# A change to a kernel

A Trainium2 kernel in raw Bass for eight cores. Each change is traced through the code before it is run; then its result is given, and at the end why.

## The inputs

From the reference program:

~~~python
kernel_name = 'mk_macaron_d1_jaxref_1024_57b0de'
~~~

The reference program's inputs, by name, type and shape, before any split over the cores:

~~~text
L0_attn_x: float32 [16, 2048, 1024]
L0_attn_mix_k: float32 [1, 1, 1024]
L0_attn_mix_v: float32 [1, 1, 1024]
L0_attn_mix_r: float32 [1, 1, 1024]
L0_attn_Wk: float32 [1024, 1024]
L0_attn_Wv: float32 [1024, 1024]
L0_attn_Wr: float32 [1024, 1024]
L0_attn_Wo: float32 [1024, 1024]
L0_attn_time_decay: float32 [16]
L0_attn_time_first: float32 [16]
L0_ffn_W_r: float32 [1024, 1024]
L0_ffn_W_k: float32 [1024, 1024]
L0_ffn_W_v: float32 [1024, 1024]
L0_ffn_mu_r: float32 [1024]
L0_ffn_mu_k: float32 [1024]
~~~

## The kernel

This version passes the check below.

~~~python
import contextlib
import numpy as np
import ml_dtypes
import concourse.bass as bass
import concourse.mybir as mybir
from concourse.bass_utils import run_bass_kernel_spmd
F32 = mybir.dt.float32
BF16 = mybir.dt.bfloat16
AF = mybir.ActivationFunctionType
ALU = mybir.AluOpType
NCORES = 8
SEQ = 2048
C = 1024
H = 16
ROWS = 2 * SEQ
BLK = 512
NBLK = SEQ // BLK
NPH = 6 * NBLK
WNAMES = ["fwkt", "fwrt", "fwvt", "wkt", "wvt", "wrt", "wot"]
MNAMES = ["mukt", "murt", "mxkt", "mxvt", "mxrt"]
RING = 6
LEAD = 16
PET = 3
def seq_of(p):
    return p % 2
def is_attn(p):
    return p % 6 in (2, 3)
def block_of(p):
    return p // 6
def ffn_no(p):
    return sum(not is_attn(q) for q in range(p))
def attn_no(p):
    return sum(is_attn(q) for q in range(p))
def n_mix(p):
    return 3 if is_attn(p) else 2
def mix_no(p):
    return sum(n_mix(q) for q in range(p))
def n_fill(p):
    return 32 if is_attn(p) else 24
def fill_no(p):
    return sum(n_fill(q) for q in range(p))
def n_early(p):
    return 2 if p < NPH and not is_attn(p - 1) else 0
def vr_fill():
    order = ["r0", "r1"]
    for j in range(8):
        order.append(f"v{j}")
        if j < 6:
            order.append(f"r{j + 2}")
    return order
VR = vr_fill()
def from_load(p):
    return p % 6 < 2
def _build_nc():
    nc = bass.Bass("TRN2", target_bir_lowering=False)
    x_d = nc.dram_tensor("x", [ROWS, C], F32, kind="ExternalInput").ap()
    out_d = nc.dram_tensor("out", [ROWS, C], F32, kind="ExternalOutput").ap()
    w_d = {n: nc.dram_tensor(n, [128, 8 * C], F32, kind="ExternalInput").ap()
           for n in WNAMES}
    idf_d = nc.dram_tensor("idf", [128, 128], BF16, kind="ExternalInput").ap()
    two_d = nc.dram_tensor("two", [128, 128], F32, kind="ExternalInput").ap()
    sml_d = nc.dram_tensor("sml", [128, 43], F32, kind="ExternalInput").ap()
    es = contextlib.ExitStack()
    sb = lambda name, shape, dt: es.enter_context(nc.sbuf_tensor(name, shape, dt))
    ps = lambda name, shape, dt: es.enter_context(nc.psum_tensor(name, shape, dt))
    sem = lambda name: es.enter_context(nc.semaphore(name))
    w_sb = {n: sb(n + "_s", [128, 8 * C], BF16) for n in WNAMES}
    w3 = {n: w_sb[n][:].rearrange("p (cc d) -> p cc d", cc=8) for n in WNAMES}
    R = [sb(f"R{s}", [128, 4 * C], F32) for s in range(2)]
    X = [sb(f"X{k}", [128, 8 * BLK], BF16) for k in range(3)]
    zfm = [sb(f"zfm{s}", [128, 8 * (LEAD + BLK)], BF16) for s in range(2)]
    z3 = [zfm[s][:].rearrange("p (cc t) -> p cc t", cc=8) for s in range(2)]
    ztm = [sb(f"ztm{k}", [128, C], BF16) for k in range(2)]
    E = sb("E", [128, 8 * BLK], F32)
    Eb = E[:].bitcast(BF16)
    S = sb("S", [128, BLK + 1], F32)
    two = sb("two_s", [128, 128], F32)
    sml = sb("sml_s", [128, 43], F32)
    small = sb("small", [128, 125], F32)
    omu = small[:, 0:40]
    dec = small[:, 40:43]
    st = [small[:, 43 + 12 * k:55 + 12 * k] for k in range(4)]
    mv = [small[:, 91 + 2 * k:93 + 2 * k] for k in range(4)]
    rn = [small[:, 99 + 2 * k:101 + 2 * k] for k in range(4)]
    scar = [small[:, 107 + 9 * s:116 + 9 * s] for s in range(2)]
    idb = w_sb["wot"][:, 0:128]
    G = [ps(f"G{k}", [128, 2 * BLK], F32) for k in range(RING // 2)]
    Tp = ps("Tp", [128, C], BF16)
    D = ps("D", [128, BLK], F32)
    ew = dec[:, 1:2]
    eu = dec[:, 2:3]
    def mu_ap(p, m, cc):
        k = 8 * (2 + m if is_attn(p) else m) + cc
        return sml[:, k:k + 1]
    def omu_ap(p, m, cc):
        k = 8 * (2 + m if is_attn(p) else m) + cc
        return omu[:, k:k + 1]
    def ek(j):
        return E[:, BLK * j:BLK * (j + 1)]
    def gj(j):
        return Eb[:, 2 * BLK * j:2 * BLK * j + BLK]
    def ka(j):
        return Eb[:, BLK * j:BLK * (j + 1)]
    def th(t):
        o = 4 * BLK + C * (t % 2)
        return E[:, o:o + C]
    def bank(f):
        o = BLK * (f % 2)
        return G[(f % RING) // 2][:, o:o + BLK]
    def banks(f):
        return G[(f % RING) // 2][:]
    def rtile(p, t):
        return R[seq_of(p)][:, C * t:C * (t + 1)]
    def slot_no(p, m):
        return (mix_no(p) + m + attn_no(p)) % 3
    def xslot(p, m):
        return X[slot_no(p, m)][:].rearrange("p (cc t) -> p cc t", cc=8)
    def gate(p, j):
        o = BLK * (j % 3)
        return X[slot_no(p, 0)][:].bitcast(F32)[:, o:o + BLK]
    def rden_of(p):
        return X[slot_no(p, 0)][:].bitcast(F32)[:, 3 * BLK:4 * BLK]
    def vbank(p, j):
        return bank(fill_no(p) + 8 + VR.index(f"v{j}"))
    def rbank(p, j):
        return bank(fill_no(p) + 8 + VR.index(f"r{j}"))
    sW = {n: [sem(f"w_{n}{k}") for k in range(8)] for n in WNAMES}
    sC = sem("consts")
    sLoad = [[sem(f"load{s}{t}") for t in range(4)] for s in range(2)]
    sStore = [[sem(f"store{s}{t}") for t in range(4)] for s in range(2)]
    sPro = sem("prologue_v")
    sDec = sem("decay")
    sT = sem("z_transposed")
    sTd = [sem("z_transposed_even"), sem("z_transposed_odd")]
    sK = sem("k_chunk")
    sR = sem("ffn_r_tile")
    sV = sem("ffn_v_tile")
    sAv = sem("attn_v_chunk")
    sAr = sem("attn_r_chunk")
    sDm = sem("den_matmul")
    sO = sem("attn_o_tile")
    aK = sem("k_evicted")
    aTf = sem("ffn_tanh")
    aTa = sem("attn_tanh")
    aD = sem("den_reciprocal")
    aN = sem("z_normed")
    aEv = sem("z_evicted")
    aZ = sem("z_before")
    aM = sem("mu_z")
    vKa = sem("ka_squared")
    vU = sem("ffn_gated")
    vR = sem("residual")
    vB = sem("bn_stats")
    vS = sem("mean_var")
    vX = sem("mixed")
    vE = sem("ek_sum")
    vDs = sem("den_steps")
    vEv = sem("ekv")
    vSc = sem("scanned")
    vNu = sem("num")
    vG = sem("g")
    gP = sem("rstd_steps")
    gR = sem("rstd")
    gOne = sem("tanh_and_one")
    gQ = sem("gate_over_den")
    def emptied():
        out = []
        for p in range(NPH):
            fi, ai = ffn_no(p), attn_no(p)
            out += [(aK, 8 * p + j + 1) for j in range(8)]
            if is_attn(p):
                for name in VR:
                    j = int(name[1])
                    out.append((vG if name[0] == "v" else aTa, 8 * ai + j + 1))
                for t in range(4):
                    out += [(vR, 4 * p + t + 1)] * 2
            else:
                for t in range(4):
                    out += [(aTf, 4 * fi + t + 1)] * 2
                    out += [(vU, 4 * fi + t + 1)] * 2
        return out
    EMPTIED = emptied()
    def used():
        out, last = {}, {}
        for p in range(NPH):
            fi, ai = ffn_no(p), attn_no(p)
            if is_attn(p):
                by = [(vG, 8 * ai + 8), (sAv, 8 * ai + 8), (sAr, 8 * ai + 8)]
            else:
                by = [(sK, 8 * p + 8), (sR, 4 * fi + 4)]
            for m in range(n_mix(p)):
                out[p, m] = last.get(slot_no(p, m))
                last[slot_no(p, m)] = by[m]
        return out
    USED = used()
    def tensor_program(t_):
        def bank_free(f):
            if f >= RING:
                t_.wait_ge(*EMPTIED[f - RING])
        def transposes(p, t):
            n = 4 * p + t
            t_.wait_ge(aN, n + 1)
            if n > 0:
                t_.wait_ge(aEv, n)
            z = ztm[n % 2]
            last = None
            for cc in range(8):
                last = t_.transpose(Tp[:, cc * 128:(cc + 1) * 128],
                                    z[:, cc * 128:(cc + 1) * 128], idb)
            last.then_inc(sT, 1)
        def weight_ready(p, name, k):
            if p in (0, 2):
                t_.wait_ge(sW[name][k], 16)
        def chunk(p, m, name, j, f):
            x = xslot(p, m)
            bank_free(f)
            weight_ready(p, name, j)
            last = None
            for cc in range(8):
                if j == 0:
                    t_.wait_ge(vX, 8 * (mix_no(p) + m) + cc + 1)
                last = t_.matmul(bank(f), w3[name][:, j, 128 * cc:128 * (cc + 1)],
                                 x[:, cc, :], start=cc == 0, stop=cc == 7)
            return last
        def token_tile(p, t, f, lhs, name):
            bank_free(f)
            bank_free(f + 1)
            last = None
            for cc in range(8):
                if t == 0:
                    weight_ready(p, name, cc)
                a = lhs(cc)
                t_.matmul(bank(f), a, w3[name][:, cc, 0:512],
                          start=cc == 0, stop=cc == 7)
                last = t_.matmul(bank(f + 1), a, w3[name][:, cc, 512:1024],
                                 start=cc == 0, stop=cc == 7)
            return last
        def k_stage(p, name):
            f0 = fill_no(p)
            for j in range(8):
                chunk(p, 0, name, j, f0 + j).then_inc(sK, 1)
                if j % 2 == 1 and 0 < p < PET - 1:
                    transposes(p + 1, j // 2)
        def ffn(p):
            f0, fi = fill_no(p) + 8, ffn_no(p)
            k_stage(p, "fwkt")
            t_.wait_ge(vX, 8 * (mix_no(p) + 2))
            x = xslot(p, 1)
            for t in range(4):
                c = slice(128 * t, 128 * (t + 1))
                token_tile(p, t, f0 + 4 * t, lambda cc: x[:, cc, c],
                           "fwrt").then_inc(sR, 1)
                if t == 0:
                    if p == 0:
                        for u in range(4):
                            transposes(1, u)
                    t_.wait_ge(vKa, 8 * fi + 8)
                token_tile(p, t, f0 + 4 * t + 2, lambda cc: ka(cc)[:, c],
                           "fwvt").then_inc(sV, 1)
        def attn(p):
            f0, ai = fill_no(p) + 8, attn_no(p)
            def o_pair(f, t, cc):
                a = gj(cc)[:, 128 * t:128 * (t + 1)]
                t_.matmul(bank(f), a, w3["wot"][:, cc, 0:512],
                          start=cc == 0, stop=cc == 7)
                return t_.matmul(bank(f + 1), a, w3["wot"][:, cc, 512:1024],
                                 start=cc == 0, stop=cc == 7)
            k_stage(p, "wkt")
            for i, name in enumerate(VR):
                j = int(name[1])
                if name[0] == "v":
                    chunk(p, 1, "wvt", j, f0 + i).then_inc(sAv, 1)
                else:
                    chunk(p, 2, "wrt", j, f0 + i).then_inc(sAr, 1)
                if i == 0:
                    t_.wait_ge(vE, 7 * (ai + 1))
                    if ai > 0:
                        t_.wait_ge(vDs, 3 * ai)
                    t_.matmul(D[:], two[:], S[:, 0:BLK], start=True,
                              stop=True).then_inc(sDm, 1)
            for ccs in (range(0, 6), range(6, 8)):
                for t in range(2):
                    f = f0 + 16 + 2 * t
                    if ccs[0] == 0:
                        bank_free(f)
                        bank_free(f + 1)
                    for cc in ccs:
                        weight_ready(p, "wot", cc)
                        t_.wait_ge(vG, 8 * ai + cc + 1)
                        last = o_pair(f, t, cc)
                    if ccs[-1] == 7:
                        last.then_inc(sO, 1)
            for t in range(2, 4):
                f = f0 + 16 + 2 * t
                bank_free(f)
                bank_free(f + 1)
                for cc in range(8):
                    last = o_pair(f, t, cc)
                last.then_inc(sO, 1)
        t_.wait_ge(sC, 16 * 3)
        for t in range(4):
            transposes(0, t)
        for p in range(NPH):
            if is_attn(p):
                attn(p)
            else:
                ffn(p)
    def vector_program(v):
        v.wait_ge(sC, 16 * 3)
        v.tensor_scalar(omu, sml[:, 0:40], -1.0, 1.0, ALU.mult, ALU.add)
        for s in range(2):
            v.memset(z3[s][:, :, 0:LEAD], 0.0)
        v.memset(small[:, 107:125], 0.0)
        v.drain().then_inc(sPro, 1)
        def stats(p, t):
            if p >= NPH:
                return
            n = 4 * p + t
            if from_load(p):
                v.wait_ge(sLoad[seq_of(p)][t], 16 * (block_of(p) + 1))
            else:
                v.wait_ge(vR, 4 * (p - 2) + t + 1)
            r = rtile(p, t)
            if n >= 4:
                v.wait_ge(vS, n - 3)
                v.wait_ge(gR, n - 3)
            v.bn_stats(st[n % 4][:, 0:6], r[:, 0:512])
            v.bn_stats(st[n % 4][:, 6:12], r[:, 512:1024]).then_inc(vB, 1)
            v.wait_ge(vB, n + 1)
            v.bn_aggr(mv[n % 4], st[n % 4]).then_inc(vS, 1)
        def mix(p, m, cc):
            if p >= NPH:
                return
            k = 8 * (mix_no(p) + m) + cc
            v.wait_ge(aM, k + 1)
            x = xslot(p, m)[:, cc, :]
            v.scalar_tensor_tensor(x, z3[seq_of(p)][:, cc,
                                                    LEAD - 1:LEAD + BLK - 1],
                                   omu_ap(p, m, cc), x, ALU.mult,
                                   ALU.add).then_inc(vX, 1)
        def late_mixes(p):
            return p > 0 and is_attn(p - 1)
        def ffn(p):
            fi, q, nx = ffn_no(p), p + 1, p + 2
            f0 = fill_no(p) + 8
            for j in range(8):
                v.wait_ge(aK, 8 * p + j + 1)
                v.tensor_mul(ka(j), ka(j), ka(j)).then_inc(vKa, 1)
                if p == 0 and j < 4:
                    stats(1, j)
                if late_mixes(p) and j < 4:
                    mix(p, 1, 4 + j)
                if j == 4 and from_load(q) and q > 1 and q < NPH:
                    stats(q, 3)
            for cc in range(8):
                mix(q, 0, cc)
            for t in range(4):
                v.wait_ge(sV, 4 * fi + t + 1)
                v.wait_ge(aTf, 4 * fi + t + 1)
                v.scalar_tensor_tensor(th(t), th(t), 1.0,
                                       banks(f0 + 4 * t + 2), ALU.add,
                                       ALU.mult).then_inc(vU, 1)
                mix(q, 1, 2 * t)
                v.wait_ge(vU, 4 * fi + t + 1)
                v.scalar_tensor_tensor(rtile(p, t), th(t), 0.25, rtile(p, t),
                                       ALU.mult, ALU.add).then_inc(vR, 1)
                mix(q, 1, 2 * t + 1)
                if not from_load(nx):
                    stats(nx, t)
                elif t > 0:
                    stats(nx, t - 1)
            if from_load(nx):
                pass
        def attn(p):
            ai, q, nx, s = attn_no(p), p + 1, p + 2, seq_of(p)
            f0 = fill_no(p) + 8
            es_ = S[:, 0:BLK]
            sx = S[:, 0:BLK]
            sy = S[:, 1:BLK + 1]
            ewb = ew.broadcast_to([128, BLK])
            rden = rden_of(p)
            for j in range(8):
                v.wait_ge(aK, 8 * p + j + 1)
                if j == 1:
                    if ai > 0:
                        v.wait_ge(vNu, 8 * ai)
                    v.tensor_add(es_, ek(0), ek(1)).then_inc(vE, 1)
                if j > 1:
                    v.wait_ge(vE, 7 * ai + j - 1)
                    v.tensor_add(es_, es_, ek(j)).then_inc(vE, 1)
                mix(p, 2, j)
                if late_mixes(p) and j < 4:
                    mix(p, 1, 4 + j)
            cb = scar[s][:, 8:9]
            v.wait_ge(sDm, ai + 1)
            v.tensor_copy(S[:, 0:1], cb)
            v.tensor_tensor_scan(sy, ewb, D[:], cb, ALU.mult,
                                 ALU.add).then_inc(vDs, 1)
            if ai > 0:
                v.wait_ge(gQ, 8 * ai)
            v.tensor_scalar(rden, D[:], eu, 2e-6, ALU.mult,
                            ALU.max).then_inc(vDs, 1)
            v.wait_ge(vDs, 3 * ai + 2)
            v.tensor_copy(cb, S[:, BLK:BLK + 1])
            v.tensor_add(rden, rden, sx).then_inc(vDs, 1)
            def gated(j):
                v.wait_ge(gQ, 8 * ai + j + 1)
                v.wait_ge(vNu, 8 * ai + j + 1)
                v.tensor_mul(gj(j), vbank(p, j), gate(p, j)).then_inc(vG, 1)
            def ekv(j):
                v.wait_ge(sAv, 8 * ai + j + 1)
                v.tensor_mul(vbank(p, j), ek(j), vbank(p, j)).then_inc(vEv, 1)
            ekv(0)
            for j in range(8):
                n = vbank(p, j)
                if j > 0:
                    v.wait_ge(vNu, 8 * ai + j)
                else:
                    v.wait_ge(vDs, 3 * ai + 3)
                cj = scar[s][:, j:j + 1]
                v.tensor_copy(S[:, 0:1], cj)
                if j > 0:
                    gated(j - 1)
                v.wait_ge(vEv, 8 * ai + j + 1)
                v.tensor_tensor_scan(sy, ewb, n, cj, ALU.mult,
                                     ALU.add).then_inc(vSc, 1)
                if j < 7:
                    ekv(j + 1)
                v.wait_ge(vSc, 8 * ai + j + 1)
                v.tensor_copy(cj, S[:, BLK:BLK + 1])
                v.scalar_tensor_tensor(n, n, eu, sx, ALU.mult,
                                       ALU.add).then_inc(vNu, 1)
            gated(7)
            mix(q, 0, 0)
            mix(q, 0, 1)
            for t in range(4):
                v.wait_ge(sO, 4 * ai + t + 1)
                v.tensor_add(rtile(p, t), rtile(p, t),
                             banks(f0 + 16 + 2 * t)).then_inc(vR, 1)
                if t < 3:
                    mix(q, 0, 2 * t + 2)
                    mix(q, 0, 2 * t + 3)
                if t > 0:
                    stats(nx, t - 1)
            stats(nx, 3)
            for cc in range(4):
                mix(q, 1, cc)
        for t in range(4):
            stats(0, t)
        for m in range(2):
            for cc in range(8):
                mix(0, m, cc)
        for p in range(NPH):
            if is_attn(p):
                attn(p)
            else:
                ffn(p)
    def scalar_program(s_):
        s_.wait_ge(sC, 16 * 3)
        s_.activation(dec[:, 0:1], sml[:, 40:41], AF.Exp)
        s_.activation(dec[:, 2:3], sml[:, 41:42], AF.Exp)
        s_.drain()
        s_.activation(dec[:, 1:2], dec[:, 0:1], AF.Exp, scale=-1.0)
        s_.drain().then_inc(sDec, 1)
        s_.wait_ge(sPro, 1)
        def tile_transposed(n):
            if n < 4 * PET:
                s_.wait_ge(sT, n + 1)
            else:
                s_.wait_ge(sTd[n % 2], 16 * ((n - 4 * PET) // 2 + 1))
        def norm(p, t):
            if p >= NPH:
                return
            n = 4 * p + t
            s_.wait_ge(gR, n + 1)
            if n >= 2:
                tile_transposed(n - 2)
            s_.activation(ztm[n % 2][:], rtile(p, t), AF.Identity,
                          bias=rn[n % 4][:, 1:2],
                          scale=rn[n % 4][:, 0:1]).then_inc(aN, 1)
        def evict_z(p, t):
            n = 4 * p + t
            if t == 0 and p >= 2:
                s_.wait_ge(vX, 8 * mix_no(p - 1))
                s_.wait_ge(aM, 8 * mix_no(p - 1))
                s_.wait_ge(aZ, 2 * p - 2)
            tile_transposed(n)
            s_.copy(z3[seq_of(p)][:, :,
                                  LEAD + 128 * t:LEAD + 128 * (t + 1)],
                    Tp[:].rearrange("p (cc t) -> p cc t",
                                    cc=8)).then_inc(aEv, 1)
        def column_before(p):
            if p >= NPH:
                return
            z = z3[seq_of(p)]
            k = (p % 6) // 2
            if p >= 2:
                s_.wait_ge(vX, 8 * mix_no(p - 1))
                s_.wait_ge(aZ, 2 * p - 2)
            s_.copy(z[:, :, LEAD - 1:LEAD], z[:, :, k:k + 1]).then_inc(aZ, 1)
        def column_kept(p):
            z = z3[seq_of(p)]
            k = (p % 6) // 2
            if p < PET:
                s_.wait_ge(aEv, 4 * p + 4)
            else:
                tile_transposed(4 * p + 2)
                tile_transposed(4 * p + 3)
            s_.wait_ge(aZ, 2 * p + 1)
            s_.copy(z[:, :, k:k + 1],
                    z[:, :, LEAD + BLK - 1:LEAD + BLK]).then_inc(aZ, 1)
        def mu_z(p, m, cc):
            if p >= NPH:
                return
            k = mix_no(p) + m
            if cc == 0:
                if m == 0:
                    column_kept(p)
                if USED[p, m]:
                    s_.wait_ge(*USED[p, m])
            s_.activation(xslot(p, m)[:, cc, :],
                          z3[seq_of(p)][:, cc, LEAD:LEAD + BLK], AF.Identity,
                          scale=mu_ap(p, m, cc)).then_inc(aM, 1)
        def after_relu(p, j):
            q = p + 1
            if q < PET:
                if j == 1:
                    evict_z(q, 0)
                    norm(q, 2)
                elif j == 3:
                    evict_z(q, 1)
                elif j == 5:
                    evict_z(q, 2)
                elif j == 6:
                    norm(q, 3)
                    column_before(q)
                elif j == 7:
                    evict_z(q, 3)
            elif j == 1:
                norm(q, 2)
            elif j == 4:
                norm(q, 3)
            elif j == 7:
                column_before(q)
        def ffn(p):
            fi, q, nx = ffn_no(p), p + 1, p + 2
            f0 = fill_no(p)
            for j in range(8):
                s_.wait_ge(sK, 8 * p + j + 1)
                s_.activation(ka(j), bank(f0 + j), AF.Relu).then_inc(aK, 1)
                if p > 0:
                    after_relu(p, j)
            if p == 0:
                column_before(1)
                norm(1, 0)
                norm(1, 1)
                evict_z(1, 0)
                norm(1, 2)
                evict_z(1, 1)
                norm(1, 3)
                evict_z(1, 2)
                evict_z(1, 3)
            for cc in range(8):
                mu_z(q, 0, cc)
            for t in range(4):
                s_.wait_ge(sR, 4 * fi + t + 1)
                if t >= 2:
                    s_.wait_ge(vR, 4 * p + t - 1)
                elif p > 0:
                    s_.wait_ge(vR, 4 * p)
                s_.activation(th(t), banks(f0 + 8 + 4 * t), AF.Tanh,
                              scale=0.5).then_inc(aTf, 1)
                if t < 2:
                    for cc in range(4):
                        mu_z(q, 1, 4 * t + cc)
                elif t - 2 < n_early(nx):
                    norm(nx, t - 2)
        def attn(p):
            ai, q, nx = attn_no(p), p + 1, p + 2
            f0 = fill_no(p)
            rden = rden_of(p)
            mu_z(p, 2, 0)
            for j in range(8):
                s_.wait_ge(sK, 8 * p + j + 1)
                if j == 4:
                    s_.wait_ge(vR, 4 * p)
                s_.activation(ek(j), bank(f0 + j), AF.Exp).then_inc(aK, 1)
                if j < 7:
                    mu_z(p, 2, j + 1)
            for j in range(8):
                s_.wait_ge(sAr, 8 * ai + j + 1)
                if j >= 3:
                    s_.wait_ge(vG, 8 * ai + j - 2)
                s_.activation(gate(p, j), rbank(p, j), AF.Tanh,
                              scale=0.5).then_inc(aTa, 1)
                if j == 1:
                    s_.wait_ge(vDs, 3 * ai + 3)
                    s_.activation(rden, rden, AF.Ln).then_inc(aD, 1)
                    s_.wait_ge(aD, 2 * ai + 1)
                    s_.activation(rden, rden, AF.Exp,
                                  scale=-1.0).then_inc(aD, 1)
                elif j >= 2 and j < 6:
                    norm(q, j - 2)
                elif j == 6:
                    column_before(q)
            for cc in range(8):
                mu_z(q, 0, cc)
            for cc in range(4):
                mu_z(q, 1, cc)
            for t in range(n_early(nx)):
                norm(nx, t)
            for cc in range(4, 8):
                mu_z(q, 1, cc)
        column_before(0)
        norm(0, 0)
        norm(0, 1)
        evict_z(0, 0)
        norm(0, 2)
        evict_z(0, 1)
        norm(0, 3)
        evict_z(0, 2)
        evict_z(0, 3)
        for m in range(2):
            for cc in range(8):
                mu_z(0, m, cc)
        for p in range(NPH):
            if is_attn(p):
                attn(p)
            else:
                ffn(p)
    def gpsimd_program(g):
        def weight(nm, first, behind):
            for k in range(first, behind):
                c = slice(C * k, C * (k + 1))
                g.dma_start(w_sb[nm][:, c], w_d[nm][:, c]).then_inc(sW[nm][k], 16)
        def rstd(p, t):
            if p >= NPH:
                return
            n = 4 * p + t
            r, m = rn[n % 4], mv[n % 4]
            g.wait_ge(vS, n + 1)
            if n >= 4:
                g.wait_ge(aN, n - 3)
            g.tensor_scalar(r[:, 1:2], m[:, 1:2], 1.0, 1e-5, ALU.mult,
                            ALU.add).then_inc(gP, 1)
            g.wait_ge(gP, 2 * n + 1)
            g.tensor_tensor(r[:, 0:1], r[:, 1:2], sml[:, 42:43],
                            ALU.pow).then_inc(gP, 1)
            g.wait_ge(gP, 2 * n + 2)
            g.tensor_scalar(r[:, 1:2], m[:, 0:1], -1.0, r[:, 0:1], ALU.mult,
                            ALU.mult).then_inc(gR, 1)
        g.wait_ge(sLoad[0][0], 16)
        weight("fwkt", 0, 8)
        g.wait_ge(sC, 16 * 3)
        for t in range(4):
            rstd(0, t)
        weight("fwrt", 0, 8)
        weight("fwvt", 0, 8)
        for t in range(4):
            rstd(1, t)
        for nm in WNAMES[3:6]:
            weight(nm, 0, 8)
        for p in range(NPH):
            if is_attn(p):
                ai = attn_no(p)
                rden = rden_of(p)
                for j in range(8):
                    g.wait_ge(aTa, 8 * ai + j + 1)
                    g.tensor_scalar(gate(p, j), gate(p, j), 1.0, None,
                                    ALU.add).then_inc(gOne, 1)
                    if j == 0:
                        g.wait_ge(aD, 2 * (ai + 1))
                    g.wait_ge(gOne, 8 * ai + j + 1)
                    g.tensor_mul(gate(p, j), gate(p, j),
                                 rden).then_inc(gQ, 1)
            if p == 1:
                g.wait_ge(sT, 4 * PET)
                weight("wot", 0, 8)
            for t in range(4):
                rstd(p + 2, t)
    def sync_program(y):
        def rows(p, t):
            o = SEQ * seq_of(p) + BLK * block_of(p) + 128 * t
            return slice(o, o + 128)
        y.dma_start(sml[:], sml_d).then_inc(sC, 16)
        y.dma_start(idb, idf_d).then_inc(sC, 16)
        y.dma_start(two[:], two_d).then_inc(sC, 16)
        for p in range(2):
            if p == 1:
                y.wait_ge(sW["fwkt"][5], 16)
            for t in range(4):
                y.dma_start(rtile(p, t),
                            x_d[rows(p, t), :]).then_inc(sLoad[p][t], 16)
        def transposed(p, t):
            if p < PET or p >= NPH:
                return
            n = 4 * p + t
            if t == 0:
                y.wait_ge(vX, 8 * mix_no(p - 1))
                y.wait_ge(aM, 8 * mix_no(p - 1))
                y.wait_ge(aZ, 2 * p - 2)
            y.wait_ge(aN, n + 1)
            y.dma_start_transpose(
                z3[seq_of(p)][:, :, LEAD + 128 * t:LEAD + 128 * (t + 1)],
                ztm[n % 2][:]).then_inc(sTd[n % 2], 16)
        def stored(p, t):
            s, b = seq_of(p), block_of(p)
            y.wait_ge(vR, 4 * p + t + 1)
            y.dma_start(out_d[rows(p, t), :],
                        rtile(p, t)).then_inc(sStore[s][t], 16)
            if b + 1 < NBLK:
                y.wait_ge(sStore[s][t], 16 * (b + 1))
                y.dma_start(rtile(p, t),
                            x_d[rows(p + 2, t), :]).then_inc(sLoad[s][t], 16)
        for p in range(NPH):
            for t in range(n_early(p + 1), 4):
                transposed(p + 1, t)
            if p % 6 < 4:
                for t in range(n_early(p + 2)):
                    transposed(p + 2, t)
            else:
                stored(p, 0)
                stored(p, 1)
                transposed(p + 2, 0)
                stored(p, 2)
                transposed(p + 2, 1)
                stored(p, 3)
        for s in range(2):
            for t in range(4):
                y.wait_ge(sStore[s][t], 16 * NBLK)
        y.nop()
    with nc.Block() as block:
        @block.tensor
        def _(tensor):
            tensor_program(tensor)
        @block.vector
        def _(vector):
            vector_program(vector)
        @block.scalar
        def _(scalar):
            scalar_program(scalar)
        @block.sync
        def _(sync):
            sync_program(sync)
        @block.gpsimd
        def _(gpsimd):
            gpsimd_program(gpsimd)
    es.close()
    return nc
def kernel(L0_attn_x, L0_attn_mix_k, L0_attn_mix_v, L0_attn_mix_r,
           L0_attn_Wk, L0_attn_Wv, L0_attn_Wr, L0_attn_Wo,
           L0_attn_time_decay, L0_attn_time_first,
           L0_ffn_W_r, L0_ffn_W_k, L0_ffn_W_v, L0_ffn_mu_r, L0_ffn_mu_k):
    f32 = np.float32
    x = np.ascontiguousarray(np.asarray(L0_attn_x, dtype=f32))
    def rows_by_chunk(w):
        a = np.asarray(w, dtype=f32).T.reshape(8, 128, C)
        return np.ascontiguousarray(a.transpose(1, 0, 2).reshape(128, 8 * C))
    def cols_by_chunk(w):
        a = np.asarray(w, dtype=f32).T.reshape(8, 128, 8, 128)
        return np.ascontiguousarray(a.transpose(1, 2, 0, 3).reshape(128, 8 * C))
    def by_head(w):
        a = np.asarray(w, dtype=f32).reshape(128, 8, C).transpose(1, 0, 2)
        return cols_by_chunk(a.reshape(C, C))
    def rows_by_head(w):
        return np.ascontiguousarray(
            np.asarray(w, dtype=f32).T.reshape(128, 8 * C))
    weights = {
        "fwkt": cols_by_chunk(L0_ffn_W_k), "fwrt": rows_by_chunk(L0_ffn_W_r),
        "fwvt": rows_by_chunk(L0_ffn_W_v), "wkt": by_head(L0_attn_Wk),
        "wvt": by_head(L0_attn_Wv), "wrt": by_head(L0_attn_Wr),
        "wot": rows_by_head(L0_attn_Wo),
    }
    def mutile(v):
        return np.asarray(v, dtype=f32).reshape(8, 128).T
    def per_partition(v):
        return np.repeat(np.asarray(v, dtype=f32).reshape(H), 128 // H)[:, None]
    sml = np.ascontiguousarray(np.concatenate(
        [mutile(L0_ffn_mu_k), mutile(L0_ffn_mu_r), mutile(L0_attn_mix_k),
         mutile(L0_attn_mix_v), mutile(L0_attn_mix_r),
         per_partition(L0_attn_time_decay), per_partition(L0_attn_time_first),
         np.full((128, 1), -0.5, f32)], axis=1))
    head = np.arange(128) // (128 // H)
    consts = {
        "idf": np.eye(128, dtype=f32).astype(ml_dtypes.bfloat16),
        "two": np.where(head[:, None] == head[None, :], f32(2), f32(0)),
        "sml": sml,
    }
    nc = _build_nc()
    in_maps = []
    for c in range(NCORES):
        m = {"x": np.ascontiguousarray(x[2 * c:2 * c + 2].reshape(ROWS, C))}
        m.update(weights)
        m.update(consts)
        in_maps.append(m)
    res = run_bass_kernel_spmd(nc, in_maps, core_ids=list(range(NCORES)))
    out = np.stack([np.asarray(r["out"], dtype=f32) for r in res.results])
    return out.reshape(16, 2048, 1024)
~~~

## The check

Each version is built for the chip and then run in the instruction-level simulator with its race detector on. The run must end, and the outputs must be finite and agree with the reference within bounds. A version can fail by a data race, a semaphore race, a deadlock, NaN or inf, wrong values, a read of memory that it has not written, or a refusal by the build. The simulator fills memory that was never written with NaN and refuses most reads of bytes that still belong to an earlier tile. The race detector takes semaphore waits and drains, with what follows from them, as order. Queue order serves between TensorE's matmuls and transposes, except in the row-tile case below; on another engine it does not order a compute instruction's write after an earlier compute instruction's read, whatever the distance. It also counts as data races, when nothing orders them, two engines on one PSUM bank and 32-partition quadrant, reads included; two matmuls from different row tiles of one tiling mode into one bank and quadrant; and two Pool instructions in which different Q7 cores both read or both write the same 16 partitions, the cores being counted from each operand's start partition. A wait on an engine's compute instruction covers its earlier compute instructions. Most reads of SBUF or PSUM bytes last written under another tensor's name are refused, padding included.

## Change 1, to the kernel above

~~~diff
--- before.py
+++ after.py
@@ -36,19 +36,25 @@
 def mix_no(p):
     return sum(n_mix(q) for q in range(p))
 def n_fill(p):
-    return 32 if is_attn(p) else 24
+    return 30 if is_attn(p) else 24
 def fill_no(p):
     return sum(n_fill(q) for q in range(p))
 def n_early(p):
-    return 2 if p < NPH and not is_attn(p - 1) else 0
+    if p >= NPH or is_attn(p - 1):
+        return 0
+    return 1 if from_load(p) else 2
 def vr_fill():
-    order = ["r0", "r1"]
-    for j in range(8):
-        order.append(f"v{j}")
-        if j < 6:
-            order.append(f"r{j + 2}")
+    order = ["v0", "r0"]
+    for j in range(1, 8):
+        order += [f"r{j}", f"v{j}"]
     return order
 VR = vr_fill()
+def by_sums(p):
+    return p % 6 in (4, 5)
+def stat_no(p):
+    return 4 * sum(not by_sums(q) for q in range(p))
+def sum_no(p):
+    return 4 * sum(by_sums(q) for q in range(p))
 def from_load(p):
     return p % 6 < 2
 def _build_nc():
@@ -81,12 +87,14 @@
     dec = small[:, 40:43]
     st = [small[:, 43 + 12 * k:55 + 12 * k] for k in range(4)]
     mv = [small[:, 91 + 2 * k:93 + 2 * k] for k in range(4)]
+    sm = [small[:, 43 + 12 * k:46 + 12 * k] for k in range(4)]
     rn = [small[:, 99 + 2 * k:101 + 2 * k] for k in range(4)]
     scar = [small[:, 107 + 9 * s:116 + 9 * s] for s in range(2)]
     idb = w_sb["wot"][:, 0:128]
     G = [ps(f"G{k}", [128, 2 * BLK], F32) for k in range(RING // 2)]
-    Tp = ps("Tp", [128, C], BF16)
-    D = ps("D", [128, BLK], F32)
+    TD = ps("TD", [128, 2 * BLK], F32)
+    Tp = TD[:, 0:BLK].bitcast(BF16)
+    D = TD[:, BLK:2 * BLK]
     ew = dec[:, 1:2]
     eu = dec[:, 2:3]
     def mu_ap(p, m, cc):
@@ -109,6 +117,8 @@
         return G[(f % RING) // 2][:, o:o + BLK]
     def banks(f):
         return G[(f % RING) // 2][:]
+    def obanks(p, t):
+        return TD[:] if t == 0 else banks(fill_no(p) + 22 + 2 * t)
     def rtile(p, t):
         return R[seq_of(p)][:, C * t:C * (t + 1)]
     def slot_no(p, m):
@@ -146,6 +156,7 @@
     aN = sem("z_normed")
     aEv = sem("z_evicted")
     aZ = sem("z_before")
+    aSq = sem("squares_summed")
     aM = sem("mu_z")
     vKa = sem("ka_squared")
     vU = sem("ffn_gated")
@@ -160,6 +171,7 @@
     vNu = sem("num")
     vG = sem("g")
     gP = sem("rstd_steps")
+    gMn = sem("minus_mean")
     gR = sem("rstd")
     gOne = sem("tanh_and_one")
     gQ = sem("gate_over_den")
@@ -172,7 +184,7 @@
                 for name in VR:
                     j = int(name[1])
                     out.append((vG if name[0] == "v" else aTa, 8 * ai + j + 1))
-                for t in range(4):
+                for t in range(1, 4):
                     out += [(vR, 4 * p + t + 1)] * 2
             else:
                 for t in range(4):
@@ -259,12 +271,21 @@
                            "fwvt").then_inc(sV, 1)
         def attn(p):
             f0, ai = fill_no(p) + 8, attn_no(p)
-            def o_pair(f, t, cc):
+            def o_pair(t, cc):
                 a = gj(cc)[:, 128 * t:128 * (t + 1)]
-                t_.matmul(bank(f), a, w3["wot"][:, cc, 0:512],
+                o = obanks(p, t)
+                t_.matmul(o[:, 0:512], a, w3["wot"][:, cc, 0:512],
                           start=cc == 0, stop=cc == 7)
-                return t_.matmul(bank(f + 1), a, w3["wot"][:, cc, 512:1024],
+                return t_.matmul(o[:, 512:1024], a,
+                                 w3["wot"][:, cc, 512:1024],
                                  start=cc == 0, stop=cc == 7)
+            def o_banks_free(t):
+                if t == 0:
+                    t_.wait_ge(vDs, 3 * ai + 3)
+                    t_.wait_ge(aEv, 4 * PET)
+                else:
+                    bank_free(f0 + 14 + 2 * t)
+                    bank_free(f0 + 15 + 2 * t)
             k_stage(p, "wkt")
             for i, name in enumerate(VR):
                 j = int(name[1])
@@ -275,28 +296,24 @@
                 if i == 0:
                     t_.wait_ge(vE, 7 * (ai + 1))
                     if ai > 0:
-                        t_.wait_ge(vDs, 3 * ai)
+                        t_.wait_ge(vR, 4 * (p - 1 if is_attn(p - 1)
+                                            else p - 5) + 1)
                     t_.matmul(D[:], two[:], S[:, 0:BLK], start=True,
                               stop=True).then_inc(sDm, 1)
             for ccs in (range(0, 6), range(6, 8)):
-                for t in range(2):
-                    f = f0 + 16 + 2 * t
+                for t in range(3):
                     if ccs[0] == 0:
-                        bank_free(f)
-                        bank_free(f + 1)
+                        o_banks_free(t)
                     for cc in ccs:
                         weight_ready(p, "wot", cc)
                         t_.wait_ge(vG, 8 * ai + cc + 1)
-                        last = o_pair(f, t, cc)
+                        last = o_pair(t, cc)
                     if ccs[-1] == 7:
                         last.then_inc(sO, 1)
-            for t in range(2, 4):
-                f = f0 + 16 + 2 * t
-                bank_free(f)
-                bank_free(f + 1)
-                for cc in range(8):
-                    last = o_pair(f, t, cc)
-                last.then_inc(sO, 1)
+            o_banks_free(3)
+            for cc in range(8):
+                last = o_pair(3, cc)
+            last.then_inc(sO, 1)
         t_.wait_ge(sC, 16 * 3)
         for t in range(4):
             transposes(0, t)
@@ -322,11 +339,12 @@
                 v.wait_ge(vR, 4 * (p - 2) + t + 1)
             r = rtile(p, t)
             if n >= 4:
-                v.wait_ge(vS, n - 3)
+                v.wait_ge(vS, stat_no(p - 1) + t + 1 if not by_sums(p - 1)
+                          else stat_no(p - 1))
                 v.wait_ge(gR, n - 3)
             v.bn_stats(st[n % 4][:, 0:6], r[:, 0:512])
             v.bn_stats(st[n % 4][:, 6:12], r[:, 512:1024]).then_inc(vB, 1)
-            v.wait_ge(vB, n + 1)
+            v.wait_ge(vB, stat_no(p) + t + 1)
             v.bn_aggr(mv[n % 4], st[n % 4]).then_inc(vS, 1)
         def mix(p, m, cc):
             if p >= NPH:
@@ -350,27 +368,32 @@
                     stats(1, j)
                 if late_mixes(p) and j < 4:
                     mix(p, 1, 4 + j)
-                if j == 4 and from_load(q) and q > 1 and q < NPH:
-                    stats(q, 3)
-            for cc in range(8):
-                mix(q, 0, cc)
+                if j in (3, 7) and from_load(q) and q > 1:
+                    stats(q, 2 if j == 3 else 3)
+            spread = from_load(q) and q > 1
+            if not spread:
+                for cc in range(8):
+                    mix(q, 0, cc)
             for t in range(4):
                 v.wait_ge(sV, 4 * fi + t + 1)
                 v.wait_ge(aTf, 4 * fi + t + 1)
                 v.scalar_tensor_tensor(th(t), th(t), 1.0,
                                        banks(f0 + 4 * t + 2), ALU.add,
                                        ALU.mult).then_inc(vU, 1)
-                mix(q, 1, 2 * t)
+                mixes = ([(t // 2, 4 * (t % 2) + i) for i in range(4)]
+                         if spread else [(1, 2 * t), (1, 2 * t + 1)])
+                half = len(mixes) // 2
+                for m, cc in mixes[:half]:
+                    mix(q, m, cc)
                 v.wait_ge(vU, 4 * fi + t + 1)
                 v.scalar_tensor_tensor(rtile(p, t), th(t), 0.25, rtile(p, t),
                                        ALU.mult, ALU.add).then_inc(vR, 1)
-                mix(q, 1, 2 * t + 1)
+                for m, cc in mixes[half:]:
+                    mix(q, m, cc)
                 if not from_load(nx):
                     stats(nx, t)
-                elif t > 0:
-                    stats(nx, t - 1)
-            if from_load(nx):
-                pass
+                elif t >= 2:
+                    stats(nx, t - 2)
         def attn(p):
             ai, q, nx, s = attn_no(p), p + 1, p + 2, seq_of(p)
             f0 = fill_no(p) + 8
@@ -431,18 +454,17 @@
                 v.scalar_tensor_tensor(n, n, eu, sx, ALU.mult,
                                        ALU.add).then_inc(vNu, 1)
             gated(7)
-            mix(q, 0, 0)
-            mix(q, 0, 1)
+            for cc in range(6):
+                mix(q, 0, cc)
             for t in range(4):
                 v.wait_ge(sO, 4 * ai + t + 1)
-                v.tensor_add(rtile(p, t), rtile(p, t),
-                             banks(f0 + 16 + 2 * t)).then_inc(vR, 1)
-                if t < 3:
-                    mix(q, 0, 2 * t + 2)
-                    mix(q, 0, 2 * t + 3)
-                if t > 0:
-                    stats(nx, t - 1)
-            stats(nx, 3)
+                v.wait_ge(gR, 4 * (nx - 1) + t + 1)
+                v.scalar_tensor_tensor(rtile(p, t), rtile(p, t), 1.0,
+                                       obanks(p, t),
+                                       ALU.mult, ALU.add,
+                                       accum_out=sm[t][:, 0:1]).then_inc(vR, 1)
+                if t < 2:
+                    mix(q, 0, 6 + t)
             for cc in range(4):
                 mix(q, 1, cc)
         for t in range(4):
@@ -475,9 +497,21 @@
             s_.wait_ge(gR, n + 1)
             if n >= 2:
                 tile_transposed(n - 2)
+            if by_sums(p):
+                s_.wait_ge(aSq, sum_no(p) + (4 if is_attn(p - 1) else t + 1))
             s_.activation(ztm[n % 2][:], rtile(p, t), AF.Identity,
                           bias=rn[n % 4][:, 1:2],
                           scale=rn[n % 4][:, 0:1]).then_inc(aN, 1)
+        def squares(p, t):
+            if p >= NPH:
+                return
+            k, n = sum_no(p) + t, 4 * p + t
+            s_.wait_ge(gMn, k + 1)
+            tile_transposed(n - 2 if t < 2 or not is_attn(p - 1) else n - 4)
+            if k > 0:
+                s_.wait_ge(aSq, k)
+            s_.activation(ztm[n % 2][:], rtile(p, t), AF.Square, bias=sm[t][:, 1:2],
+                          accum_out=sm[t][:, 2:3]).then_inc(aSq, 1)
         def evict_z(p, t):
             n = 4 * p + t
             if t == 0 and p >= 2:
@@ -536,6 +570,24 @@
                     column_before(q)
                 elif j == 7:
                     evict_z(q, 3)
+            elif from_load(q):
+                if j == 4:
+                    norm(q, 1)
+                elif j == 7:
+                    norm(q, 2)
+                    norm(q, 3)
+                    column_before(q)
+            elif by_sums(q):
+                if j == 2:
+                    squares(q, 2)
+                elif j == 3:
+                    squares(q, 3)
+                elif j == 5:
+                    norm(q, 2)
+                elif j == 6:
+                    norm(q, 3)
+                elif j == 7:
+                    column_before(q)
             elif j == 1:
                 norm(q, 2)
             elif j == 4:
@@ -560,8 +612,10 @@
                 norm(1, 3)
                 evict_z(1, 2)
                 evict_z(1, 3)
-            for cc in range(8):
-                mu_z(q, 0, cc)
+            spread = from_load(q) and q > 1
+            if not spread:
+                for cc in range(8):
+                    mu_z(q, 0, cc)
             for t in range(4):
                 s_.wait_ge(sR, 4 * fi + t + 1)
                 if t >= 2:
@@ -570,11 +624,22 @@
                     s_.wait_ge(vR, 4 * p)
                 s_.activation(th(t), banks(f0 + 8 + 4 * t), AF.Tanh,
                               scale=0.5).then_inc(aTf, 1)
-                if t < 2:
+                if spread:
+                    if t == 0:
+                        for cc in range(8):
+                            mu_z(q, 0, cc)
+                    elif t < 3:
+                        for cc in range(4):
+                            mu_z(q, 1, 4 * t - 4 + cc)
+                    else:
+                        for u in range(n_early(nx)):
+                            norm(nx, u)
+                elif t < 2:
                     for cc in range(4):
                         mu_z(q, 1, 4 * t + cc)
-                elif t - 2 < n_early(nx):
-                    norm(nx, t - 2)
+                elif t == 3:
+                    for u in range(n_early(nx)):
+                        norm(nx, u)
         def attn(p):
             ai, q, nx = attn_no(p), p + 1, p + 2
             f0 = fill_no(p)
@@ -587,6 +652,8 @@
                 s_.activation(ek(j), bank(f0 + j), AF.Exp).then_inc(aK, 1)
                 if j < 7:
                     mu_z(p, 2, j + 1)
+                if by_sums(q) and j in (2, 5):
+                    squares(q, 2 if j == 2 else 3)
             for j in range(8):
                 s_.wait_ge(sAr, 8 * ai + j + 1)
                 if j >= 3:
@@ -607,10 +674,14 @@
                 mu_z(q, 0, cc)
             for cc in range(4):
                 mu_z(q, 1, cc)
+            squares(nx, 0)
+            for cc in range(4, 6):
+                mu_z(q, 1, cc)
+            squares(nx, 1)
+            for cc in range(6, 8):
+                mu_z(q, 1, cc)
             for t in range(n_early(nx)):
                 norm(nx, t)
-            for cc in range(4, 8):
-                mu_z(q, 1, cc)
         column_before(0)
         norm(0, 0)
         norm(0, 1)
@@ -638,17 +709,28 @@
                 return
             n = 4 * p + t
             r, m = rn[n % 4], mv[n % 4]
-            g.wait_ge(vS, n + 1)
+            if by_sums(p):
+                g.wait_ge(aSq, sum_no(p) + t + 1)
+                mean, var, by = sm[t][:, 1:2], sm[t][:, 2:3], 1.0 / C
+            else:
+                g.wait_ge(vS, stat_no(p) + t + 1)
+                mean, var, by = m[:, 0:1], m[:, 1:2], 1.0
             if n >= 4:
                 g.wait_ge(aN, n - 3)
-            g.tensor_scalar(r[:, 1:2], m[:, 1:2], 1.0, 1e-5, ALU.mult,
+            g.tensor_scalar(r[:, 1:2], var, by, 1e-5, ALU.mult,
                             ALU.add).then_inc(gP, 1)
             g.wait_ge(gP, 2 * n + 1)
             g.tensor_tensor(r[:, 0:1], r[:, 1:2], sml[:, 42:43],
                             ALU.pow).then_inc(gP, 1)
             g.wait_ge(gP, 2 * n + 2)
-            g.tensor_scalar(r[:, 1:2], m[:, 0:1], -1.0, r[:, 0:1], ALU.mult,
-                            ALU.mult).then_inc(gR, 1)
+            g.tensor_scalar(r[:, 1:2], mean, 1.0 if by_sums(p) else -1.0,
+                            r[:, 0:1], ALU.mult, ALU.mult).then_inc(gR, 1)
+        def minus_mean(p, t):
+            if p >= NPH:
+                return
+            g.wait_ge(vR, 4 * (p - 2) + t + 1)
+            g.tensor_scalar(sm[t][:, 1:2], sm[t][:, 0:1], -1.0 / C, None,
+                            ALU.mult).then_inc(gMn, 1)
         g.wait_ge(sLoad[0][0], 16)
         weight("fwkt", 0, 8)
         g.wait_ge(sC, 16 * 3)
@@ -676,8 +758,18 @@
             if p == 1:
                 g.wait_ge(sT, 4 * PET)
                 weight("wot", 0, 8)
-            for t in range(4):
-                rstd(p + 2, t)
+            if is_attn(p):
+                minus_mean(p + 2, 0)
+                minus_mean(p + 2, 1)
+                rstd(p + 2, 0)
+                minus_mean(p + 2, 2)
+                rstd(p + 2, 1)
+                minus_mean(p + 2, 3)
+                rstd(p + 2, 2)
+                rstd(p + 2, 3)
+            else:
+                for t in range(4):
+                    rstd(p + 2, t)
     def sync_program(y):
         def rows(p, t):
             o = SEQ * seq_of(p) + BLK * block_of(p) + 128 * t
@@ -719,11 +811,9 @@
                 for t in range(n_early(p + 2)):
                     transposed(p + 2, t)
             else:
-                stored(p, 0)
-                stored(p, 1)
+                for t in range(3):
+                    stored(p, t)
                 transposed(p + 2, 0)
-                stored(p, 2)
-                transposed(p + 2, 1)
                 stored(p, 3)
         for s in range(2):
             for t in range(4):
~~~

### Trace

1. The diff, hunk by hunk.
- `n_fill` for attention goes 32 to 30. `n_early` gives 1 for load phases. `vr_fill` becomes v0, r0, r1, v1, r2, v2, ..., r7, v7. `by_sums`, `stat_no`, `sum_no` are added.
- `sm` views alias the first three columns of each `st`. `TD` (4 KiB of PSUM) replaces `Tp` and `D`, now its halves. `obanks` puts output tile 0 in `TD`.
- New semaphores `aSq`, `gMn`. `EMPTIED` drops two entries per attention phase.
- Tensor `attn`: `o_pair`, `o_banks_free`, a new wait before the D matmul, and output tiles 0 to 2 split over two cc ranges.
- Vector: `stats` waits renumbered, `spread` mixes in ffn, the attention residual with `accum_out`, and reordered mixes of q.
- Scalar: `squares`, changed places for `norm` and `mu_z`.
- Pool: `rstd` has two sources; `minus_mean` is added. Sync: order of `stored` and `transposed`.

2. PSUM. `G` is 3 x 4 KiB, `TD` is 4 KiB: 16 KiB, all eight banks, as before. Halves of `TD` at 0 and 2048 bytes are separate banks. Attention fills: 8 for k, 16 for VR, 6 for output tiles 1 to 3. `fill_no(p) + 22 + 2 * t` at t=1 is f0+14+2 = f0+16, matching `o_banks_free`, which waits on f0+16 and f0+17. 30 and 24 are even, so `banks(f)` always starts on an even fill. This closes.

3. Could the new VR order deadlock over banks? Index of v0 is 0, r0 is 1; for j >= 1, r_j is 2j and v_j is 2j+1. Index 6 (r3) needs v0 freed, vG 8ai+1. `gated(0)` needs gQ 1, so aTa 1 (r0, index 1) and aD, which follows r1 (index 2). Index 9 (v4) needs v1 freed, `gated(1)`, issued in vector trip 2; v4 is first asked for by `ekv(4)` in trip 3. Last: v7 at index 15 needs index 9, v4, `gated(4)` in trip 5, while `ekv(7)` is in trip 6. No cycle.

4. Does v0 as the first chunk after k get correct inputs? `chunk(p, 1, "wvt", 0, f0)` waits, for each cc,
`t_.wait_ge(vX, 8 * (mix_no(p) + m) + cc + 1)` with j == 0. The count assumes mixes of one phase are made in the order m = 0, 1, 2. Trace p=2: `late_mixes(2)` asks `is_attn(1)`, false. ffn(1) made m = 0 and 1 in full, so the count is right there.

5. Trace p=3: `is_attn(2)` is true, so `late_mixes(3)` holds. `mix_no(3)` = 2+2+3 = 7, so phase 3 starts at vX 56. Vector `attn(2)` makes (0,0) to (0,7), then `for cc in range(4): mix(q, 1, cc)`: vX reaches 68. In `attn(3)` the loop does
`mix(p, 2, j)` and then `mix(p, 1, 4 + j)`. The increments are:
 69 for (2,0), 70 for (1,4), 71 for (2,1), 72 for (1,5), 73 for (2,2), 74 for (1,6), 75 for (2,3), 76 for (1,7), then 77 to 80 for (2,4) to (2,7).
 v0 waits for 65 to 72. At cc=4 the wait is 69, met by (2,0), but the column block read is written at 70. At cc=5 the wait is 70 and the write is 72. At cc=6: 71 against 74. At cc=7: 72 against 76. None of the four reads is covered by its own wait.

6. Why the earlier order was sound: r0 came first and waited 8*(7+2)+cc+1 = 73 to 80. For cc=0 to 4 the writes are 69, 71, 73, 75, 77 against waits of 73 to 77, and later ones match exactly. After r0 every mix of phase 3 was done, so v0's loose count did no harm. That cover left with the swap.

7. Does another wait on TensorE order the late mixes before v0? `bank_free(f0)` is EMPTIED[f0-6], the k fill j=2: aK 8*3+3 = 27. Scalar reaches that Exp after mu_z(3,2,0) to (3,2,2), whose `USED` waits name earlier phases. `squares(4, 2)` comes after that Exp and its gMn chain rests on vR of phase 2, made before these mixes. `weight_ready` is only for p 0 and 2, and the k chunks wait on vX for m=0. `t_.wait_ge(vE, 7 * (ai + 1))` comes after chunk v0 has been issued, so it covers nothing here. Vector itself waits for aK 8p+j+1 before each late pair, and it adds `ek` terms between them, so it can lag TensorE. Nothing orders mix (1,7), increment 76, before the v0 matmul of cc=7.

8. The accesses concern the same bytes: `xslot(3, 1)[:, 4..7, :]`, written by VectorE in place over Scalar's mu_z result, read by the matmul as moving operand. The Trainium skill's architecture page says engines run in parallel and synchronise only through semaphores, so queue positions give no order here.

9. Would an earlier fault stop the run? Phase 2 scalar: `squares(4, 0)` waits gMn 1, from vR 9, from sO 1, from vG 8; the vector mixes before it need mu_z(3,0,..), already issued on ScalarE. `rstd(4, 0)` waits aSq 1 and aN 13, norm(3,0), issued in the tanh loop. `minus_mean(4, 2)` follows and feeds `squares(4, 2)` in attn(3). It flows. `sm[t]` aliasing: the phase 2 residual waits gR 12+t+1, rstd(3,t), which waited vS after bn_aggr read `st[t]`. `TD` tile 0 waits vDs 3 and aEv 12, so D's readers and the Tp evictions are over. The residual has one PSUM input with an SBUF one; the PSUM page allows one tensor input from PSUM. `accum_out` and Square write fp32 SBUF columns. These close.

10. Weighing: bank renumbering and the sum statistics hold in the places traced. The missing order is at v0 of phase 3 (and again in phases 9, 15, 21), present on every schedule because no wait names those mixes, whether or not the bytes happen to arrive in time. Even with stale data the values would be finite, so the expected first failure is the detector's report of VectorE write against TensorE read.

Verdict before the run: it fails with a data race (chance of passing: 4 in 100).

### Result

The version failed with a data race.

~~~text
RaceCondition: Single-core race (core 0)
READ(X0) without proper synchronization with prior op WRITE(X0) which is DVE instruction #218, but this READ is only synchronized with DVE instructions through #217.
Prior Instruction I-7019 : DVE TensorScalarPtr out=[dt.bfloat16@X0_set+2048:[[4096, 128], [1, 512]]] in=[dt.bfloat16@zfm1_set+2127:[[4224, 128], [1, 512]], dt.float32@small_set+28:[[125, 128], [1, 1]], dt.bfloat16@X0_set+2048:[[4096, 128], [1, 512]]] op0=AluOpType.mult reverse0=False op1=AluOpType.add reverse1=False apply_transpose=False is_tensor_scalar_addr=False is_scalar_tensor_tensor=True is_tensor_tensor_scan=False negate_second_output=False  update:S[mixed]++1
Current Instruction I-1112 :  PE Matmult out=[dt.float32@G1_set:[[1024, 128], [1, 512]]] in=[dt.bfloat16@X0_set+2048:[[4096, 128], [1, 512]], dt.bfloat16@wvt_s_set+512:[[8192, 128], [1, 128]]] start_tensor_calc=False stop_tensor_calc=False tile_size=(128, 128) tile_position=(0, 0) 
~~~

## Trying a fix

Steps 5 to 7 found this. `small_set+28` is mix (1,4) of phase 3, DVE #218, vX 70; the PE read with `wvt_s_set+512` is v0 at cc=4, whose wait for 69 covers #217. Each late block needs the count of its own mix: cc-3 more.

~~~diff
--- before.py
+++ after.py
@@ -231,5 +231,8 @@
             for cc in range(8):
                 if j == 0:
-                    t_.wait_ge(vX, 8 * (mix_no(p) + m) + cc + 1)
+                    late = (m == 1 and cc >= 4 and is_attn(p)
+                            and is_attn(p - 1))
+                    t_.wait_ge(vX, 8 * (mix_no(p) + m) + cc + 1 +
+                               (cc - 3 if late else 0))
                 last = t_.matmul(bank(f), w3[name][:, j, 128 * cc:128 * (cc + 1)],
                                  x[:, cc, :], start=cc == 0, stop=cc == 7)
~~~

In phase 3 v0 now waits for 70, 72, 74 and 76 at cc=4 to 7, exactly the late mixes; phases 9, 15 and 21 follow. Those mixes need only k evictions and ScalarE products that do not depend on v0, so no cycle arises. The main risk is a fault hidden later, in the sum statistics, shared ztm tiles or PSUM reuse; the waits recounted there hold, so a pass is likely. Chance of passing: 85 in 100.

The patched version passed the check.

The run confirms the trace's fault and the forecast; the patched version was not run on a chip. The patch cures the fault: v0 now waits for each late mix at its own increment. It adds no order beyond that and keeps the whole change. The counts of r0 for cc = 0 to 3 (73 to 76) still exceed their writes (69 to 75), but v0's wait for 76 already covers them, so nothing there needs mending.

## Why change 1 failed

The code decides the rule: a wait on a shared counter must reach the producer's own increment unless other waits or drains already order the read after it, and `8 * (mix_no(p) + m) + cc + 1` falls short of it for the late mixes (1,4) to (1,7) of phase 3, since the mixes there are not made in the order m = 0, 1, 2. Before the change, r0's larger waits covered the interleaved mixes for v0. The Trainium skill's architecture page says engines synchronise only through semaphores, so a chip could read the unmixed block too (not run).

The trace in hindsight. The verdict was right, and by the real cause. Step 5 decided it, and step 6 found what had protected the old order.

Step 9 is loose at "`accum_out` and Square write fp32 SBUF columns": Square's main output is `ztm`, BF16, [128, C]; the fp32 columns are the accumulator outputs. The conclusion there stands.

The pass of the patched version bears out, for the simulator, what steps 2, 3 and 9 concluded: bank renumbering, a `VR` order without deadlock, `TD` reuse and the `sm` aliasing. No run tested these hunks alone. That stale data would be finite (step 10) was not run.

To carry over. When a change reorders consumers that wait on one shared counter, list the producer's real increment order and recompute each wait against it, since an earlier consumer's larger wait may have been covering a count that was wrong.
